# A change to a kernel

A Trainium2 kernel in raw Bass. Each change is traced through the code before it is run; then its result is given, and at the end why.

## The inputs

From the reference program:

~~~python
kernel_name = 'mk_seq_postln_d1_jaxref_r8_49c361'
_drawn_inputs = setup_inputs
def setup_inputs(seed: int=0):
    np.random.seed(seed)
    _w = jnp.asarray
    def _L0_attn_setup():
        import jax, jax.numpy as jnp
        import numpy as np
        N_HEAD = 16
        N_EMBED = 256
        N_BLOCK = 256
        THETA = 10000.0
        def _rope_cos_sin(n_head, head_dim):
            freqs = THETA ** (-(jnp.arange(0, head_dim, 2, dtype=jnp.float32) / head_dim))
            t = jnp.arange(n_head, dtype=jnp.float32)
            ang = jnp.outer(t, freqs)
            return (jnp.cos(ang)[None, :, None, :], jnp.sin(ang)[None, :, None, :])
        def _apply_rope(x, cos, sin):
            B, H, T, hd = x.shape
            xp = x.reshape(B, H, T, hd // 2, 2)
            a, b = (xp[..., 0], xp[..., 1])
            out = jnp.stack([a * cos - b * sin, a * sin + b * cos], axis=-1)
            return out.reshape(B, H, T, hd)
        key = jax.random.key(seed)
        ks = jax.random.split(key, 5)
        E = N_EMBED
        x = jax.random.normal(ks[0], (2, 256, E), dtype=jnp.float32)
        s = 1.0 / np.sqrt(E)
        w_attn = jax.random.normal(ks[1], (E, 3 * E), dtype=jnp.float32) * s
        b_attn = jnp.zeros((3 * E,), dtype=jnp.float32)
        w_proj = jax.random.normal(ks[2], (E, E), dtype=jnp.float32) * s
        b_proj = jnp.zeros((E,), dtype=jnp.float32)
        return {'x': x, 'w_attn': w_attn, 'b_attn': b_attn, 'w_proj': w_proj, 'b_proj': b_proj}
    _L0_attn_in = _L0_attn_setup()
    def _L0_ffn_setup():
        import jax, jax.numpy as jnp
        import numpy as np
        D_MODEL = 256
        FFN = 512
        N_EXPERTS = 8
        TOP_K = 2
        key = jax.random.key(seed)
        k1, k2, k3, k4 = jax.random.split(key, 4)
        scale = 0.02
        hidden_states = jax.random.normal(k1, (4, 128, D_MODEL), dtype=jnp.float32)
        router_w = jax.random.normal(k2, (N_EXPERTS, D_MODEL), dtype=jnp.float32) * scale
        ws = jax.random.normal(k3, (N_EXPERTS, 2 * FFN, D_MODEL), dtype=jnp.float32) * scale
        w2s = jax.random.normal(k4, (N_EXPERTS, D_MODEL, FFN), dtype=jnp.float32) * scale
        return {'hidden_states': hidden_states, 'router_w': router_w, 'ws': ws, 'w2s': w2s}
    _L0_ffn_in = _L0_ffn_setup()
    _d = {'L0_attn_x': _L0_attn_in['x'], 'L0_attn_w_attn': _L0_attn_in['w_attn'], 'L0_attn_b_attn': _L0_attn_in['b_attn'], 'L0_attn_w_proj': _L0_attn_in['w_proj'], 'L0_attn_b_proj': _L0_attn_in['b_proj'], 'L0_ffn_router_w': _L0_ffn_in['router_w'], 'L0_ffn_ws': _L0_ffn_in['ws'], 'L0_ffn_w2s': _L0_ffn_in['w2s']}
    _x0 = _d['L0_attn_x']
    _d['L0_attn_x'] = jax.random.normal(jax.random.fold_in(jax.random.key(seed), 1), (4, 512, 256), dtype=_x0.dtype)
    del _x0
    return _d
def setup_inputs(seed=0):
    import zlib
    import numpy as np
    out = dict(_drawn_inputs(seed))
    spreads = {'L0_attn_b_attn': (0.0, 0.751), 'L0_attn_b_proj': (0.0, 0.1)}
    factors = {'L0_ffn_router_w': 3.812, 'L0_ffn_ws': 3.319, 'L0_ffn_w2s': 3.322}
    for name, (base, spread) in spreads.items():
        noise = np.random.default_rng([zlib.crc32(name.encode()), seed]).standard_normal(out[name].shape)
        drawn = base * np.exp(spread * noise) if base else spread * noise
        out[name] = jnp.asarray(drawn.astype(out[name].dtype))
    for name, factor in factors.items():
        out[name] = (out[name] * factor).astype(out[name].dtype)
    return out
~~~

## The kernel

This version passes the check below. Parts that the changes do not touch are left out, as marked.

~~~python
import concourse.bass as bass
from concourse import mybir
from contextlib import ExitStack
import numpy as np
F32 = mybir.dt.float32
BF16 = mybir.dt.bfloat16
F16 = mybir.dt.float16
I32 = mybir.dt.int32
U32 = mybir.dt.uint32
ALU = mybir.AluOpType
ACT = mybir.ActivationFunctionType
AX = mybir.AxisListType
P = 128
B, T, E = 4, 512, 256
H, HD = 16, 16
NTOK = B * T
# ... lines 17 to 23 left out
QPART = [0, 0, 0, 1, 2, 1]
KPART = [0, 1, 2, 0, 0, 1]
QRUNS = ((0, 0, 1), (1, 0, 1), (2, 0, 3), (5, 1, 1))
KRUNS = ((0, 0, 3), (3, 0, 1), (4, 0, 2))
SK = HD * len(QPART)
MPARTS = 2
SKM = SK + MPARTS * GH
NX, FF, TOPK = 8, 512, 2
REGION = NTOK
NTILES = NTOK * TOPK // P + NX - 1
TRIO = 3
NTAB = P
NLIST = NTILES + TRIO
NEARLY = ((B - 1) * T * TOPK - NX * (P - 1) + P - 1) // P
NLATE = NTILES - NEARLY
NSLOT = P
NCOL = NX * (REGION // P) + NTILES
ROW = E + TOPK
EPS = 1e-5
LOW = -3e38
XSCALE = 2.0 ** 11
WSCALE = 2.0 ** 15
UNIT = FF
# ... lines 47 to 53 stand in the diff
class Tally:
    def __init__(self):
        self.n = 0
    def step(self):
        self.n += 1
        return self.n
def block_kernel(nc, x, xT, w_attn, b_attn, w_proj, b_proj, router_wT, w1T, w2T, cos_sin, cf, cb, kones, tokid, unused, out):
    ctx = ExitStack()
    with ctx:
        def sb(name, shape, dt=F32):
            return ctx.enter_context(nc.sbuf_tensor(name, shape, dt))
        def sem(name):
            return ctx.enter_context(nc.semaphore(name))
        def dram(name, shape, dt):
            return nc.dram_tensor(name, shape, dt, kind="Internal").ap()
        qk_dram = dram("qk_parts", (2, B, NG, PARTS, HD, GH, T), BF16)
        x1_dram = dram("x1_rows", (NTOK + P, ROW), F32)
        acc_dram = dram("sum_rows", (NTOK + P, E), F32)
        W1 = sb("W1", [P, SPARE + NUNIT * UNIT])
        w1h = W1[:, :].bitcast(F16)
        CF = sb("CF", [P, cf.shape[1]])
        ident = CF[:, 0:P]
        iota8, ebase8 = CF[:, 128:136], CF[:, 136:144]
# ... lines 77 to 86 left out
        X1P = X1S[:, :, 0:E].bitcast(F16)
        X1W = X1S[:, :, E:ROW]
        IDH = sb("IDH", [P, P], F16)
# ... lines 90 to 97 left out
        HM, HB, RI, WS2 = (sb(n, [P, NSPLIT]) for n in ("HM", "HB", "RI", "WS2"))
# ... lines 99 to 101 left out
        SW = sb("SW", [P, 1])
        CW = sb("CW", [P, 1])
# ... lines 104 to 106 left out
        KQ = [sb(f"KQ{g}", [P, 2, GH, T], BF16) for g in range(NG)]
        K, Q = ([KQ[g][:, n, :, :] for g in range(NG)] for n in range(2))
        W2 = [KQ[g][:, :, :, :].rearrange("p a h t -> p (a h t)").bitcast(F32) for g in range(2)]
        W2 += [sb(f"W2{g}", [P, NX * E])[:, :] for g in range(2, 4)]
        VA = [sb(f"VA{p}", [P, TT, GH, 2 * HD]) for p in range(2)]
        O = sb("O", [P, T])
        PT = [sb(f"PT{n}", [P, 2 * T]) for n in range(NTG)]
# ... lines 114 to 143 left out
        A16 = sb("A16", [P, TT * TOPK, P], F16)
        B16 = sb("B16", [P, TT * TOPK, P], F16)
        SHIFT = sb("SHIFT", [P, P])
        ACC = sb("ACC", [P, NCOL])
        SLI = sb("SLI", [P, TT, TOPK], I32)
        CODE, BIT = (sb(n, [P, NCOL], I32) for n in ("CODE", "BIT"))
        TD = sb("TD", [P, NCOL, 1 + TOPK], I32)
        TDF = TD[:, :, :].bitcast(F32)
        WA = W1[:, 0:2304].rearrange("p (k f) -> p k f", k=3)
        WR = W1[:, 2304:3840].rearrange("p (k f) -> p k f", k=3)
        RT = W1[:, 3840:4096].rearrange("p (k f) -> p k f", k=2)
        RTMP = W1[:, 4096:5120].rearrange("p (k f) -> p k f", k=4)
        XTB = [W1[:, 5120 + 1024 * n:6144 + 1024 * n].rearrange("p (k t) -> p k t", k=KC) for n in range(B)]
        QF = [W1[:, 9216 + 512 * n:9728 + 512 * n] for n in range(4)]
        R1 = [W1[:, 11264 + 512 * n:11776 + 512 * n] for n in range(4)]
        PB = [W1[:, 13312 + 768 * n:14080 + 768 * n].bitcast(BF16).rearrange("p (r t) -> p r t", r=3) for n in range(4)]
        BC = sb("BC", [P, 4])
        ONE = sb("ONE", [P, 1])
        EX0 = sb("EX0", [P, 1])
        XGR = [Q[3].rearrange("p h t -> p (h t)").bitcast(F32)[:, ROW * n:ROW * n + ROW] for n in range(3)]
        XG = [rows[:, 0:E].bitcast(F16) for rows in XGR]
        XGW = [rows[:, E:ROW] for rows in XGR]
        XGT = [PT[1][:, 256 * n:256 * n + 256].bitcast(F16).rearrange("p (r k t) -> p r k t", r=2, k=KC) for n in range(3)]
        SIL, HH = PT[2][:, 0:512], PT[2][:, 512:1024]
        HT = PT[3][:, 0:512].rearrange("p (k t) -> p k t", k=4)
        YS = [PT[4][:, 256 * n:256 * n + 256] for n in range(3)]
        JUNK = PT[0][:, :]
        HHI, HLO = (PT[0][:, 256 * n:256 * n + 256].bitcast(F16) for n in range(2))
        HTH = PT[0][:, 512:1024].bitcast(F16).rearrange("p (r k t) -> p r k t", r=2, k=FF // P)
        W2H = [VR[:, :, :].rearrange("p n f -> p (n f)")[:, 1024 * k:1024 * k + 1024].bitcast(F16) for k in range(FF // P)]
        W2L = [v.rearrange("p h t -> p (h t)").bitcast(F16) for v in (K[2], Q[2], K[3])]
        W2L += [AO[:, :, :].rearrange("p n f -> p (n f)").bitcast(F16)]
        IDXA = sb("IDXA", [P, NTILES, 1 + TOPK], I32)
        PICK = IDXA[:, :, :].bitcast(F32)
        WT = sb("WT", [P, TOPK])
        WS = sb("WS", [P, NTILES])
        NF = sb("NF", [P, NX])
        GE = sb("GE", [P, NX, 16])
        NT = sb("NT", [P, NX])
        CT = sb("CT", [P, NX])
        FT = sb("FT", [P, NX])
        TAKEN = sb("TAKEN", [P, NX])
        STEPS = sb("STEPS", [P, NX])
        LEFT = sb("LEFT", [P, NX])
        G8 = sb("G8", [P, NX, NX])
        GJ, GP = (XT1[0:1, :, :, :].rearrange("p n k t -> p (n k t)")[:, n * NLIST * NX:(n + 1) * NLIST * NX].rearrange("p (j e) -> p j e", e=NX) for n in range(2))
        EJ = sb("EJ", [1, NLIST])
        PJ = sb("PJ", [1, NLIST])
        RJ = sb("RJ", [1, NLIST])
        PS = ctx.enter_context(nc.psum_tensor("PS", [P, 8, 512], F32))
        bank = [PS[:, n, :] for n in range(8)]
        Sb = [bank[0], bank[1]]
        STb = [PS[:, 2 + 2 * n:4 + 2 * n, :] for n in range(2)]
        Ob = bank[6]
# ... lines 198 to 206 left out
        names = ("S", "Sf", "np", "pool", "qm", "ST", "exp", "pv", "va", "ocp", "ot", "rc", "nrm",
                 "mt", "at", "atc", "ap", "res", "x1", "xb", "tp", "xt", "lgp", "lg", "mc", "rkp", "rk", "mrun", "dve", "dl", "ex",
                 "ab", "tm", "tacc", "dec", "cp", "cnt", "var", "rs", "wts", "tab", "xh", "xl", "sq", "sqp", "f2", "root", "sc", "hi", "lo", "lop",
                 "sq2", "sqp2", "f22", "root2", "sc2", "hi2", "lo2")
# ... lines 211 to 214 left out
        f = {n: sem("c_" + n) for n in ("xt", "xgt", "g", "u", "sil", "h", "th", "ht", "yp", "ys", "ws", "ri", "hhi", "hlo", "ws2", "th2", "hta", "htd")}
        s_g = [sem(f"s_xg{q}") for q in range(TRIO)]
        s_acc = sem("s_acc")
        G, U, XP, HP, YP = bank[0], bank[1], bank[2], bank[3], bank[4]
        XPh = XP.bitcast(F16)
        HPh = [b.bitcast(F16)[:, 0:FF] for b in (HP, bank[5])]
# ... lines 221 to 224 left out
        def rope_views(k):
            pair = WA[:, k, 0:2 * E].rearrange("p (q f two) -> p two q f", two=2, q=2)
            turned = WR[:, k, 0:2 * E].rearrange("p (w two f h) -> p two w h f", two=2, f=HD // 2, h=GH)
            return [[pair[:, n, :, :] for n in range(2)], [turned[:, n, :, :, :] for n in range(2)],
# ... lines 229 to 248 left out
        def _(act):
# ... lines 250 to 259 left out
            def middle_part(b, c):
                act.wait_ge(a["r"], 4 * b + c + 1)
                act.activation(PB[c][:, 1, :], R1[c], ACT.Copy).then_inc(a["m"], 1)
            act.wait_ge(a["bc"], 1)
            for b in range(B):
                for c in range(4):
# ... lines 266 to 272 left out
                    act.activation(PB[c][:, 0, :], QF[c], ACT.Copy).then_inc(a["h"], 1)
# ... lines 274 to 277 left out
        def _(dve):
# ... lines 279 to 293 left out
            for k in range(KC):
# ... lines 295 to 303 left out
                dve.tensor_tensor(reven, heads(tmp[0]), heads(tmp[1]), ALU.subtract)
# ... lines 305 to 308 left out
            (even, odd), (reven, rodd), (cos, sin) = [[v[0:1] for v in pair] for pair in rope_views(KC)]
# ... lines 310 to 313 left out
            dve.tensor_tensor(reven, heads(tmp[0]), heads(tmp[1]), ALU.subtract)
# ... lines 315 to 321 left out
            def last_part(b, c):
                dve.wait_ge(a["m"], 4 * b + c + 1)
                dve.tensor_tensor(PB[c][:, 2, :], R1[c], PB[c][:, 1, :], ALU.subtract).then_inc(a["l"], 1)
            dve.wait_ge(s_bv, 16)
            for b in range(B):
                for c in range(4):
                    dve.wait_ge(a["h"], 4 * b + c + 1)
                    dve.tensor_tensor(R1[c], QF[c], PB[c][:, 0, :], ALU.subtract).then_inc(a["r"], 1)
# ... lines 330 to 412 left out
        TB = bank[5:7]
# ... lines 414 to 422 left out
        def _(sp):
# ... lines 424 to 449 left out
            def load_w2(n):
                sp.dma_start(W2[n], w2T[:, n * NX * E:(n + 1) * NX * E]).then_inc(s_w, 16)
# ... lines 452 to 460 left out
        def _(pool):
# ... lines 462 to 465 left out
            def fill_v(b, k):
# ... lines 467 to 469 left out
                for j in range(TT):
                    last = pool.tensor_copy(VA[g % 2][:, j, :, 0:HD],
                                            VR[:, bass.ds(row * TT + j, 1), g * GH * HD:(g + 1) * GH * HD].rearrange("p o (h d) -> p (o h) d", d=HD))
                last.then_inc(s["va"], 1)
            def maxima(b, g):
# ... lines 475 to 480 left out
                pool.tensor_tensor(part[1], NM[:, 0, :, :], part[0], ALU.subtract).then_inc(s["np"], 1)
# ... lines 482 to 487 left out
            def normal_rows(b, h):
                settle(pool, s["rs"], b * 2 + h + 1)
                for n in (2 * h, 2 * h + 1):
                    last = pool.tensor_scalar(X1[:, n, :], XB[:, n, :], MV[:, n, 0:1], RS[:, n, :], ALU.subtract, ALU.mult)
                last.then_inc(s["x1"], 1)
            def x1_low(b):
                pool.wait_ge(s["x1"], b * 2 + 2)
                pool.wait_ge(s["xh"], b + 1)
                pool.tensor_tensor(X1P[:, :, E:2 * E], X1[:, :, :], X1P[:, :, 0:E], ALU.subtract).then_inc(s["xl"], 1)
# ... lines 497 to 500 left out
            def scales():
# ... lines 502 to 506 left out
                pool.tensor_scalar(CW[:, :], ROOT[1][:, :], 1.0 / (WSCALE * XSCALE), None, ALU.mult).then_inc(s["sc"], 1)
                pool.wait_ge(s["sc"], 2)
            def weights_low(u):
                pool.wait_ge(s["hi"], u + 1)
                link(pool.tensor_scalar(WLO[:, :], W1[:, SPARE + u * UNIT:SPARE + (u + 1) * UNIT], SW[:, :], None, ALU.mult))
                pool.tensor_tensor(w1h[:, (2 * u + 1) * UNIT:(2 * u + 2) * UNIT], WLO[:, :], w1h[:, 2 * u * UNIT:(2 * u + 1) * UNIT],
                                   ALU.subtract).then_inc(s["lop"], 1)
# ... lines 514 to 549 left out
            def pick(j):
                column = pool.value_load(TAB[0:1, 0, j:j + 1], min_val=0, max_val=NCOL - 1)
                pool.tensor_copy(IDXA[:, j, :], TD[:, bass.ds(column, 1), :].rearrange("p o c -> p (o c)")).then_inc(s["cp"], 1)
            def gather(j):
# ... lines 554 to 559 left out
                pool.indirect_dma_start(XGR[q], None, rows, bass.IndirectOffsetOnAxis(ap=IDXA[:, j, 0:1], axis=0)).then_inc(s_g[q], 16)
            def down_scales():
                pool.wait_ge(s["f22"], 1)
# ... lines 563 to 567 left out
            def add_result(j):
                pool.wait_ge(f["ys"], j + 1)
                if j:
                    pool.wait_ge(s_acc, j * 16)
                pool.indirect_dma_start(acc_dram, bass.IndirectOffsetOnAxis(ap=IDXA[:, j, 0:1], axis=0), YS[j % TRIO], None,
# ... lines 573 to 583 left out
            for j in range(NTILES):
# ... lines 585 to 593 left out
                if n < NTILES:
# ... lines 595 to 604 left out
            add_result(NTILES - 1)
        @block.scalar
        def _(act):
            def exps(b, k, n):
# ... lines 609 to 611 left out
                act.activation(PT[n][:, :], STb[slot_of(k, n)].rearrange("p a n -> p (a n)"), ACT.Exp).then_inc(s["exp"], 1)
            def outputs(b, k):
                act.wait_ge(s["pv"], (b * NG + k - 3) * 3 + 3)
                act.activation(O[:, :], Ob, ACT.Copy).then_inc(s["ocp"], 1)
            def ao_columns(b, h, src):
                act.wait_ge(s["at"], b * 2 + h + 1)
                act.activation(XT1[:, 2 * h:2 * h + 2, :, :].rearrange("p n k t -> p (n k t)"), src, ACT.Copy).then_inc(s["atc"], 1)
            def x1_columns(b, h, src):
                act.wait_ge(s["tp"], b * 2 + h + 1)
                act.activation(XT1[:, 2 * h:2 * h + 2, :, :].rearrange("p n k t -> p (n k t)"), src, ACT.Copy, scale=1.0 / XSCALE).then_inc(s["xt"], 1)
# ... lines 622 to 624 left out
            def max_rows(b, k):
                u, g = b * NG + k, (k - 1) % NG
                act.wait_ge(s["mt"], u)
                act.activation(Q[g][SK:SKM, :, :], maxb[SK:SKM, 0:T].unsqueeze(1).broadcast_to([MPARTS * GH, GH, T]),
                               ACT.Copy).then_inc(s["qm"], 1)
            def squares(c):
# ... lines 631 to 633 left out
                act.activation(W1[:, 0:SPARE], W1[:, bass.ds(SPARE + c * 2 * UNIT, 2 * UNIT)], ACT.Square,
                               accum_out=SQ[:, bass.ds(c, 1)]).then_inc(s["sq"], 1)
            def weights_high(units):
                for u in range(*units):
# ... lines 638 to 643 left out
                    act.activation(w1h[:, 2 * u * UNIT:(2 * u + 1) * UNIT], W1[:, SPARE + u * UNIT:SPARE + (u + 1) * UNIT], ACT.Copy,
                                   scale=SW[:, :]).then_inc(s["hi"], 1)
            def x1_high(b):
# ... lines 647 to 649 left out
                act.activation(X1P[:, :, 0:E], X1[:, :, :], ACT.Copy).then_inc(s["xh"], 1)
# ... lines 651 to 654 left out
            def store_x1(b):
                act.wait_ge(s["x1"], b * 2 + 2)
                act.dma_start(acc_dram[bass.ds(b * T, T), :].rearrange("(n p) f -> p n f", p=P), X1[:, :, :]).then_inc(s_x1w, 16)
# ... lines 658 to 692 left out
                step(B, k, tails=False)
            act.activation(EX0[:, :], ONE[:, :], ACT.Silu)
            def columns(j):
                act.wait_ge(f["xt"], j + 1)
                act.activation(XGT[j % TRIO].rearrange("p r k t -> p (r k t)"), XPh[:, 0:2 * E], ACT.Copy).then_inc(f["xgt"], 1)
            def silu(j):
                act.wait_ge(f["g"], j + 1)
                act.activation(SIL, G, ACT.Silu, scale=CW[:, :]).then_inc(f["sil"], 1)
            def result(j):
                act.wait_ge(f["yp"], j + 1)
                act.wait_ge(f["ws"], j + 1)
                if j >= TRIO:
                    act.wait_ge(s_acc, (j - TRIO + 1) * 16)
                act.activation(YS[j % TRIO], YP[:, 0:E], ACT.Copy, scale=WS[:, j:j + 1]).then_inc(f["ys"], 1)
            def down_squares(c):
                act.wait_ge(s["sq2"], c + 1)
                act.activation(JUNK, W2[c // 2][:, c % 2 * 1024:c % 2 * 1024 + 1024], ACT.Square,
                               accum_out=SQ2[:, c:c + 1]).then_inc(s["sq2"], 1)
            def down_high(u):
                act.wait_ge(s["sc2"], 2)
                act.activation(W2H[u // 4][:, u % 4 * 512:u % 4 * 512 + 512], W2[u // 4][:, u % 4 * 512:u % 4 * 512 + 512], ACT.Copy,
                               scale=SW2[:, :]).then_inc(s["hi2"], 1)
            def hidden_high(j):
                i = j - SPLIT_FROM
                act.wait_ge(f["ri"], i + 1)
                act.activation(HHI, HH, ACT.Copy, scale=RI[:, i:i + 1]).then_inc(f["hhi"], 1)
            def hidden_columns(j):
                act.wait_ge(f["th2"], j - SPLIT_FROM + 1)
                act.wait_ge(f["yp"], j)
                act.activation(HTH[:, 0, :, :].rearrange("p k t -> p (k t)"), HPh[0], ACT.Copy).then_inc(f["hta"], 1)
            def split_result(j):
                act.wait_ge(f["yp"], j + 1)
                act.wait_ge(f["ws2"], j - SPLIT_FROM + 1)
                act.wait_ge(s_acc, (j - TRIO + 1) * 16)
                act.activation(YS[j % TRIO], YP[:, 0:E], ACT.Copy, scale=WS2[:, j - SPLIT_FROM:j - SPLIT_FROM + 1]).then_inc(f["ys"], 1)
            columns(0)
            for h in range(2):
                ao_columns(B - 1, h, TB[h])
            for j in range(SPLIT_FROM):
                columns(j + 1)
                silu(j)
                if j:
                    result(j - 1)
                if j == 3:
                    for h in range(2):
                        x1_columns(B - 1, h, TB[h])
                    x1_high(B - 1)
                elif j == 4:
                    store_x1(B - 1)
                elif j == 5:
                    gate_exp(B - 1)
                elif j == 7:
                    store_rows(B - 1)
                if 1 <= j < 1 + N2 // 4:
                    for c in range(2 * (j - 1), 2 * (j - 1) + 2):
                        down_squares(c)
# ... lines 749 to 769 stand in the diff
            def link(ins):
                ins.then_inc(s["dve"], 1)
                settle(dve, s["dve"], t.step())
            def reduces(b, k, n):
                u, p = b * NG + k, k % 2
                settle(dve, s["S"], u * NSG + n + 1)
                if n == 0:
                    after(early(b, k, 2), (dve, s["np"], u - 1))
                for h, i, at in granule(n):
                    w = (i + 1) * P
                    src = Sb[n % 2][:, at:at + w]
                    last = dve.tensor_tensor_reduce(src, src, maskS[:, TT * P - w:], 1.0, LOW, ALU.add, ALU.max, MX[p][:, h, i:i + 1])
                last.then_inc(s["Sf"], 1)
            def normalise(b, k):
                w, g = b * NG + k - 3, (k - 3) % NG
                dve.wait_ge(s["ot"], w + 1)
                dve.reciprocal(RC[:, :, :, :], Ot[:, :, :, HD:HD + 1]).then_inc(s["rc"], 1)
                dve.wait_ge(s["rc"], w + 1)
                if k == 3 and not early(b, k, NG):
                    dve.wait_ge(s["at"], b * 2)
                dve.tensor_tensor(AO[:, :, g * GH * HD:(g + 1) * GH * HD].rearrange("p i (h d) -> p i h d", d=HD), Ot[:, :, :, 0:HD],
                                  RC[:, :, :, :].broadcast_to([P, TT, GH, HD]), ALU.mult).then_inc(s["nrm"], 1)
            def post(b, h, src):
# ... lines 793 to 808 left out
            def route(r, part):
# ... lines 810 to 822 left out
                elif part == 3:
                    settle(dve, s["dve"], done["index"])
                    dve.tensor_tensor(DL[:, :], MVX[:, :, 1], MVX[:, :, 0], ALU.subtract).then_inc(s["dl"], 1)
# ... lines 826 to 863 left out
                elif part == 10:
# ... lines 865 to 867 left out
                    dve.tensor_tensor(C8[:, :, :], SLF[:, :, :], S8[:, :, :], ALU.subtract)
# ... lines 869 to 879 left out
                elif part == 14:
                    src = {B - 2: bank[1], B - 1: TB[0]}.get(r, MISC)[:, 0:P]
# ... lines 882 to 896 left out
            def weights_low(units):
                for u in units:
                    dve.wait_ge(s["hi"], u + 1)
                    dve.scalar_tensor_tensor(w1h[:, (2 * u + 1) * UNIT:(2 * u + 2) * UNIT], W1[:, SPARE + u * UNIT:SPARE + (u + 1) * UNIT], SW[:, :],
                                             w1h[:, 2 * u * UNIT:(2 * u + 1) * UNIT], ALU.mult, ALU.subtract).then_inc(s["lo"], 1)
            def early_table():
# ... lines 903 to 913 left out
                link(dve.tensor_tensor(PJ[:, 0:NEARLY], jidx[0:1, 0:NEARLY], PJ[:, 0:NEARLY], ALU.subtract))
                entries(0, NEARLY)
                link(dve.tensor_tensor(TAKEN[:, :], FT[:, :], CT[:, :], ALU.subtract))
                link(dve.tensor_scalar(TAKEN[:, :], TAKEN[:, :], float(NEARLY), 0.0, ALU.add, ALU.max))
                link(dve.tensor_tensor(TAKEN[:, :], TAKEN[:, :], FT[:, :], ALU.min))
                dve.tensor_tensor(STEPS[:, 0:NX - 1], TAKEN[:, 1:NX], TAKEN[:, 0:NX - 1], ALU.subtract)
# ... lines 920 to 928 left out
            def late_table(part):
# ... lines 930 to 935 left out
                elif part == 1:
                    link(dve.tensor_tensor(LEFT[:, :], NT[:, :], TAKEN[:, :], ALU.subtract))
                    dve.tensor_tensor(NT[:, :], LEFT[:, :], STEPS[:, :], ALU.subtract)
# ... lines 939 to 943 left out
                elif part == 3:
                    link(dve.tensor_tensor(GP[:, 0:NLATE, :], GJ[:, 0:NLATE, :], NT[0:1, :].unsqueeze(1).broadcast_to([1, NLATE, NX]), ALU.mult))
                    link(dve.tensor_reduce(PJ[:, 0:NLATE], GP[:, 0:NLATE, :], AX.X, ALU.add))
                    link(dve.tensor_tensor(PJ[:, 0:NLATE], jidx[0:1, 0:NLATE], PJ[:, 0:NLATE], ALU.subtract))
# ... lines 948 to 950 left out
            def x1_low(b):
                settle(dve, s["xh"], b + 1)
                dve.tensor_tensor(X1P[:, :, E:2 * E], X1[:, :, :], X1P[:, :, 0:E], ALU.subtract).then_inc(s["xl"], 1)
# ... lines 954 to 971 left out
            dve.tensor_copy(IDH[:, :], ident)
# ... lines 973 to 978 left out
            link(dve.tensor_scalar(ACC[:, P:NCOL], ONESF[:, 0:NTILES], DF[:, :], None, ALU.mult))
# ... lines 980 to 993 left out
            def combine_weight(j):
                dve.wait_ge(s_g[j % TRIO], nth(j))
                dve.tensor_tensor_reduce(WT[:, :], XGW[j % TRIO], PICK[:, j, 1:1 + TOPK], 1.0, 0.0, ALU.mult, ALU.add, WS[:, j:j + 1]).then_inc(f["ws"], 1)
            def down_low(u):
                at = slice(u % 4 * 512, u % 4 * 512 + 512)
                dve.wait_ge(s["hi2"], u + 1)
                dve.scalar_tensor_tensor(W2L[u // 4][:, at], W2[u // 4][:, at], SW2[:, :], W2H[u // 4][:, at],
                                         ALU.mult, ALU.subtract).then_inc(s["lo2"], 1)
            def hidden(j):
                i = j - SPLIT_FROM
                combine_weight(j)
                dve.wait_ge(f["sil"], j + 1)
                dve.wait_ge(f["u"], j + 1)
                if i == 0:
                    dve.wait_ge(f["th"], SPLIT_FROM)
                else:
                    dve.wait_ge(f["hlo"], i)
                dve.scalar_tensor_tensor(HH, U, CW[:, :], SIL, ALU.mult, ALU.mult).then_inc(f["h"], 1)
                dve.wait_ge(f["h"], j + 1)
                link(dve.tensor_reduce(HM[:, i:i + 1], HH, AX.X, ALU.max, apply_absolute_value=True))
                link(dve.tensor_scalar(HB[:, i:i + 1], HM[:, i:i + 1], 1e-30, HSCALE, ALU.max, ALU.mult))
                dve.reciprocal(RI[:, i:i + 1], HB[:, i:i + 1]).then_inc(f["ri"], 1)
                dve.wait_ge(f["ws"], j + 1)
                dve.scalar_tensor_tensor(WS2[:, i:i + 1], WS[:, j:j + 1], HB[:, i:i + 1], CC[:, :], ALU.mult, ALU.mult).then_inc(f["ws2"], 1)
            def hidden_low(j):
                i = j - SPLIT_FROM
                dve.wait_ge(f["hhi"], i + 1)
                dve.scalar_tensor_tensor(HLO, HH, RI[:, i:i + 1], HHI, ALU.mult, ALU.subtract).then_inc(f["hlo"], 1)
            def hidden_columns(j):
                dve.wait_ge(f["th2"], j - SPLIT_FROM + 1)
                dve.wait_ge(f["yp"], j)
                dve.tensor_copy(HTH[:, 1, :, :].rearrange("p k t -> p (k t)"), HPh[1]).then_inc(f["htd"], 1)
            for j in range(SPLIT_FROM):
                combine_weight(j)
                if j == 0:
                    post(B - 1, 0, TB[0])
                dve.wait_ge(f["sil"], j + 1)
                dve.wait_ge(f["u"], j + 1)
                if j:
                    dve.wait_ge(f["th"], j)
                dve.scalar_tensor_tensor(HH, U, CW[:, :], SIL, ALU.mult, ALU.mult).then_inc(f["h"], 1)
                if j == 0:
                    post(B - 1, 1, TB[1])
                dve.wait_ge(f["th"], j + 1)
                if j:
                    dve.wait_ge(f["yp"], j)
                dve.tensor_copy(HT.rearrange("p k t -> p (k t)"), HP).then_inc(f["ht"], 1)
                if j == 4:
                    x1_low(B - 1)
                    for part in range(4):
                        route(B - 1, part)
                elif j == 5:
                    for part in range(4, 6):
                        route(B - 1, part)
                elif j == 6:
                    for part in range(6, 11):
                        route(B - 1, part)
                elif j == 7:
                    for part in range(11, 14):
                        route(B - 1, part)
                elif j == 8:
                    route(B - 1, 14)
                    late_table(0)
                elif 9 <= j < 13:
                    if j == 11:
                        route(B - 1, 15)
                    late_table(j - 8)
                if j == 5:
                    dve.wait_ge(s["sqp2"], 1)
                    link(dve.tensor_reduce(F22[0][:, :], TB[1][:, 0:N2 // 2], AX.X, ALU.add))
                    dve.tensor_scalar(F22[1][:, :], F22[0][:, :], 1e-30, None, ALU.max).then_inc(s["f22"], 1)
                if 9 <= j < 9 + N2 // 2:
# ... lines 1066 to 1077 stand in the diff
            def S(b, k, n):
                u, p = b * NG + k, k
                if n == 0:
                    pe.wait_ge(s_kq[k], (b + 1) * (16 * (len(QRUNS) + len(KRUNS))))
                after(early(b, k, 1) and n < 2, (pe, s["Sf"], u * NSG + n - 1))
                dst = Sb[n % 2]
                for h, i, at in granule(n):
                    w = (i + 1) * P
                    last = mm(dst[:, at:at + w], Q[p][0:SK, h, i * P:(i + 1) * P], K[p][0:SK, h, 0:w], start=True, stop=True)
                last.then_inc(s["S"], 1)
            def where(h, j):
                if j == 2:
                    return 4, h // 2, 2 * P * (h % 2)
                return (0 if j == 0 else 2) + h // 2, h % 2, (0, 0, 0, 3 * P)[j]
            def ST(b, k, n):
                v, g = b * NG + k - 2, (k - 2) % NG
                if n == 0:
                    pe.wait_ge(s["qm"], v + 1)
                after(early(b, k, 3) and n < 2, (pe, s["exp"], v * NTG + n - 1))
                for h in range(GH):
                    for j in range(TT):
                        gr, bk, at = where(h, j)
                        if gr != n:
                            continue
                        dst = STb[slot_of(k, n)][:, bk, :]
                        mm(dst[:, at:at + T - j * P], K[g][0:SKM, h, j * P:(j + 1) * P], Q[g][0:SKM, h, j * P:T], start=True, stop=False)
                        last = mm(dst[:, at:at + P], identb, maskT, start=False, stop=True)
                last.then_inc(s["ST"], 1)
            def PV(b, k, n, lag=2):
# ... lines 1107 to 1114 left out
                for j in ((0,), (1, 3), (2,))[n]:
                    for h in range(GH):
                        gr, bk, at = where(h, j)
                        last = mm(Ob[32 * h:32 * h + 32, j * P:T], VA[p][:, j, h, :], PT[gr][:, bk * T + at:bk * T + at + T - j * P],
# ... lines 1119 to 1127 left out
            def outputs_T(b, k, last_reader):
# ... lines 1129 to 1131 left out
                for i in range(TT):
                    last = nc.tensor.transpose(MISC[:, i * P:(i + 1) * P], O[:, i * P:(i + 1) * P], ident)
                last.then_inc(s["ot"], 1)
            def ao_T(b, h, last_reader, dst=MISC):
                if last_reader:
                    pe.wait_ge(*last_reader)
                for n in range(2):
                    for k in range(KC):
                        last = nc.tensor.transpose(dst[:, (n * KC + k) * P:(n * KC + k + 1) * P], AO[:, 2 * h + n, k * P:(k + 1) * P], ident)
                last.then_inc(s["at"], 1)
            def out_proj(b, h, last_reader, dst=MISC):
                pe.wait_ge(*last_reader)
                for n in range(2):
                    for k in range(KC):
                        last = mm(dst[:, n * E:(n + 1) * E], XT1[:, 2 * h + n, k, :], WP[:, k, :], start=(k == 0), stop=(k == KC - 1))
                last.then_inc(s["ap"], 1)
            def x1_T(b, h, last_reader, dst=MISC):
# ... lines 1149 to 1151 left out
                for n in range(2):
                    for k in range(KC):
                        last = nc.tensor.transpose(dst[:, (n * KC + k) * P:(n * KC + k + 1) * P], X1[:, 2 * h + n, k * P:(k + 1) * P], ident)
                last.then_inc(s["tp"], 1)
            def logits(b, last_reader):
                if last_reader:
                    pe.wait_ge(*last_reader)
                for n in range(TT):
                    if n % 2 == 0 and not last_reader:
                        pe.wait_ge(s["xt"], b * 2 + n // 2 + 1)
                    for k in range(KC):
                        last = mm(MISC[:, n * NX:(n + 1) * NX], XT1[:, n, k, :], RW[:, k, :], start=(k == 0), stop=(k == KC - 1))
                last.then_inc(s["lgp"], 1)
            def ranks(b, last_reader):
# ... lines 1166 to 1168 left out
                for n in range(TT):
                    dst = MISC[:, n * NX:(n + 1) * NX]
                    mm(dst, tri, MC[:, n, :], start=True, stop=False)
                    for m in range(n):
                        mm(dst, onesb, MC[:, m, :], start=False, stop=False)
                    last = mm(dst, onesb, MRUN[:, :], start=False, stop=True)
                last.then_inc(s["rkp"], 1)
            def slots(r, dst, reader):
                pe.wait_ge(*reader)
                pe.wait_ge(s["ab"], r + 1)
                for i in range(TT * TOPK):
                    last = mm(dst[:, 0:P], A16[:, i, :], B16[:, i, :], start=(i == 0), stop=(i == TT * TOPK - 1))
                last.then_inc(s["tm"], 1)
            def step(b, k, tails=True, routing=True):
# ... lines 1183 to 1191 left out
                for n in range(NSG):
# ... lines 1193 to 1225 left out
                    if last_steps(b) and (k, n) == END_COUNT_AT:
                        pe.wait_ge(s["mrun"], B)
                        pe.wait_ge(s["Sf"], NU * NSG)
                        mm(bank[0][:, 0:NX], onesb, MRUN[:, :], start=True, stop=True).then_inc(s["cnt"], 1)
# ... lines 1230 to 1236 left out
            for b in range(2, B):
                for k in range(NG):
                    if (b, k) == (2, 0):
                        pe.wait_ge(s["sq"], KC * NX + 1)
                        pe.wait_ge(s["Sf"], b * NG * NSG)
                        mm(bank[0][:, 0:KC * NX], ONESF[:, :], SQ[:, :], start=True, stop=True).then_inc(s["sqp"], 1)
# ... lines 1243 to 1249 left out
            def rows_T(j):
                pe.wait_ge(s_g[j % TRIO], nth(j))
                if j:
                    pe.wait_ge(f["xgt"], j)
                for k in range(2 * KC):
                    last = nc.tensor.transpose(XPh[:, k * P:(k + 1) * P], XG[j % TRIO][:, k * P:(k + 1) * P], IDH[:, :])
                last.then_inc(f["xt"], 1)
            def half(j, e, dst, n, done):
                for k in range(KC):
                    for x_part, w_part in ((0, 0), (0, 1), (1, 0)):
                        at = (e + k * NX) * (4 * UNIT) + (2 * n + w_part) * UNIT
                        last = mm(dst, XGT[j % TRIO][:, x_part, k, :], w1h[:, bass.ds(at, UNIT)], start=(k == x_part == w_part == 0), stop=(k == KC - 1 and x_part == 1))
                last.then_inc(done, 1)
            def gate(j, e):
                pe.wait_ge(f["xgt"], j + 1)
                if j:
                    pe.wait_ge(f["sil"], j)
                half(j, e, G, 0, f["g"])
            def up(j, e):
                if j:
                    pe.wait_ge(f["h"], j)
                half(j, e, U, 1, f["u"])
            def hidden_T(j):
                pe.wait_ge(f["h"], j + 1)
                if j:
                    pe.wait_ge(f["ht"], j)
                for k in range(FF // P):
                    last = nc.tensor.transpose(HP[:, k * P:(k + 1) * P], HH[:, k * P:(k + 1) * P], ident)
                last.then_inc(f["th"], 1)
            def down(j, e):
                pe.wait_ge(f["ht"], j + 1)
                if j:
                    pe.wait_ge(f["ys"], j)
                for k in range(FF // P):
                    last = mm(YP[:, 0:E], HT[:, k, :], W2[k][:, bass.ds(e * E, E)], start=(k == 0), stop=(k == FF // P - 1))
                last.then_inc(f["yp"], 1)
            def split_hidden_T(j):
                i = j - SPLIT_FROM
                if i:
                    pe.wait_ge(f["hta"], i)
                    pe.wait_ge(f["htd"], i)
                else:
                    pe.wait_ge(f["ht"], SPLIT_FROM)
                pe.wait_ge(f["hhi"], i + 1)
                pe.wait_ge(f["hlo"], i + 1)
                for r, part in enumerate((HHI, HLO)):
                    for k in range(FF // P):
                        last = nc.tensor.transpose(HPh[r][:, k * P:(k + 1) * P], part[:, k * P:(k + 1) * P], IDH[:, :])
                last.then_inc(f["th2"], 1)
            def split_down(j, e):
                i = j - SPLIT_FROM
                pe.wait_ge(f["hta"], i + 1)
                pe.wait_ge(f["htd"], i + 1)
                pe.wait_ge(f["ys"], j)
                if i == 0:
                    pe.wait_ge(s["lo2"], N2)
                for k in range(FF // P):
                    for h_part, w_part in ((0, W2H), (0, W2L), (1, W2H)):
# ... lines 1308 to 1313 stand in the diff
            rows_T(0)
            for h in range(2):
                ao_T(r, h, (s["nrm"], NU), TB[h])
            pe.wait_ge(s["lop"], len(POOL_UNITS))
            pe.wait_ge(s["lo"], NUNIT - len(POOL_UNITS))
            e_before = None
            for j in range(SPLIT_FROM):
                e = expert(j)
                gate(j, e)
                rows_T(j + 1)
                if j == 0:
                    out_proj(r, 0, (s["atc"], r * 2 + 1), TB[0])
                up(j, e)
                if j == 0:
                    out_proj(r, 1, (s["atc"], r * 2 + 2), TB[1])
                if j:
                    down(j - 1, e_before)
                if j == 3:
                    for h in range(2):
                        x1_T(r, h, None, TB[h])
                elif j == 4:
                    logits(r, None)
                elif j == 6:
                    ranks(r, (s["lg"], B))
                elif j == 8:
                    slots(r, TB[0], (s["xt"], B * 2))
                    pe.wait_ge(s["rk"], B)
                    pe.wait_ge(s["mrun"], B + 1)
                    mm(MISC[:, 0:NX], onesb, MRUN[:, :], start=True, stop=True).then_inc(s["cnt"], 1)
                if j == 5:
                    pe.wait_ge(s["xt"], B * 2)
                    pe.wait_ge(s["sq2"], N2 // 2 + 1)
                    mm(TB[1][:, 0:N2 // 2], ONESF[:, :], SQ2[:, :], start=True, stop=True).then_inc(s["sqp2"], 1)
                hidden_T(j)
                e_before = e
            experts = [None, e_before]
            for j in range(SPLIT_FROM, NTILES):
                if j == NEARLY:
# ... lines 1352 to 1370 stand in the diff
        s_in, s_out = [sem(f"s_in{c}") for c in range(NCHUNK)], sem("s_out")
        YB = [PT[c // 2][:, c % 2 * CTILES * E:(c % 2 + 1) * CTILES * E].rearrange("p (n f) -> p n f", n=CTILES) for c in range(NCHUNK)]
        END = O[:, :]
        ST = END[:, 0:96].rearrange("p (n k) -> p n k", k=6)
        MVA = END[:, 96:128].rearrange("p (n k) -> p n k", k=2)
        VEA, RSA, NMA = (END[:, 128 + 16 * n:144 + 16 * n].unsqueeze(2) for n in range(3))
        @block.sync
        def _(sp):
            sp.wait_ge(s_acc, 16 * NTILES)
            for q in range(TRIO):
                sp.wait_ge(s_g[q], 16 * (NTILES // TRIO))
            for c in range(NCHUNK):
                sp.dma_start(YB[c], acc_dram[0:NTOK, :].rearrange("(p n) f -> p n f", p=P)[:, c * CTILES:(c + 1) * CTILES, :]).then_inc(s_in[c], 16)
            for c in range(NCHUNK):
                sp.wait_ge(d["out"], c + 1)
                sp.dma_start(out.rearrange("(p n) f -> p n f", p=P)[:, c * CTILES:(c + 1) * CTILES, :], YB[c]).then_inc(s_out, 16)
            sp.wait_ge(s_out, 16 * NCHUNK)
        @block.gpsimd
        def _(pool):
            for c in range(NCHUNK):
                row = slice(c * CTILES, (c + 1) * CTILES)
                pool.wait_ge(d["ve"], c + 1)
                pool.tensor_tensor(RSA[:, row, :], VEA[:, row, :], MHALF[:, :].unsqueeze(1).broadcast_to([P, CTILES, 1]), ALU.pow).then_inc(d["rs"], 1)
# ... lines 1394 to 1417 left out
        def _(act):
            for c in range(NCHUNK):
                act.wait_ge(d["nm"], c + 1)
                for n in range(CTILES):
                    m = c * CTILES + n
                    last = act.activation(YB[c][:, n, :], YB[c][:, n, :], ACT.Identity, bias=NMA[:, m, :], scale=RSA[:, m, :])
# ... lines 1424 to 1448 left out
def kernel(**inputs):
# ... lines 1450 to 1454 left out
    arrays = {
        "x": x, "xT": x.T, "w_attn": a["L0_attn_w_attn"], "b_attn": a["L0_attn_b_attn"], "w_proj": a["L0_attn_w_proj"].reshape(KC, P, E),
        "b_proj": a["L0_attn_b_proj"], "router_wT": a["L0_ffn_router_w"].T,
        "w1T": a["L0_ffn_ws"].transpose(2, 0, 1).reshape(KC, P, NX, 2 * FF).transpose(1, 0, 2, 3).reshape(P, -1),
        "w2T": a["L0_ffn_w2s"].transpose(2, 0, 1).reshape(FF // P, P, NX, E).transpose(1, 0, 2, 3).reshape(P, -1),
# ... lines 1460 to 1468 left out
~~~

## The check

Each version is built for the chip and then run in the instruction-level simulator with its race detector on. The run must end, and the outputs must be finite and agree with the reference within bounds. A version can fail by a data race, a semaphore race, a deadlock, NaN or inf, wrong values, a read of memory that it has not written, or a refusal by the build. The simulator fills memory that was never written with NaN and refuses most reads of bytes that still belong to an earlier tile.

## Change 1, to the kernel above

~~~diff
--- before.py
+++ after.py
@@ -47,7 +47,8 @@
 NUNIT = KC * NX * 2
 SPARE = 2 * UNIT
 SPLIT_FROM = 17
-NSPLIT = NTILES - SPLIT_FROM
+LAST = NTILES - 1
+NSPLIT = LAST - SPLIT_FROM
 HSCALE = 2.0 ** -14
 N2 = FF // P * NX * E // 512
 NSG, NTG = 10, 5
@@ -749,21 +750,23 @@
                 if 7 <= j < 7 + N2 // 2:
                     for u in range(2 * (j - 7), 2 * (j - 7) + 2):
                         down_high(u)
-            for j in range(SPLIT_FROM, NTILES):
+            for j in range(SPLIT_FROM, LAST):
                 act.wait_ge(f["h"], j)
                 silu(j)
+                columns(j + 1)
                 if j == SPLIT_FROM:
                     result(j - 1)
                 elif j >= SPLIT_FROM + 2:
                     split_result(j - 2)
-                if j + 1 < NTILES:
-                    columns(j + 1)
+                hidden_high(j)
                 if j > SPLIT_FROM:
                     hidden_columns(j - 1)
-                hidden_high(j)
-            split_result(NTILES - 2)
-            hidden_columns(NTILES - 1)
-            split_result(NTILES - 1)
+            act.wait_ge(f["h"], LAST)
+            silu(LAST)
+            split_result(LAST - 2)
+            hidden_columns(LAST - 1)
+            split_result(LAST - 1)
+            result(LAST)
         @block.vector
         def _(dve):
             t = Tally()
@@ -1066,12 +1069,20 @@
                     for u in range(2 * (j - 9), 2 * (j - 9) + 2):
                         down_low(u)
             dve.wait_ge(s["sc2"], 2)
-            for j in range(SPLIT_FROM, NTILES):
+            for j in range(SPLIT_FROM, LAST):
                 hidden(j)
                 if j > SPLIT_FROM:
                     hidden_columns(j - 1)
                 hidden_low(j)
-            hidden_columns(NTILES - 1)
+            combine_weight(LAST)
+            dve.wait_ge(f["sil"], LAST + 1)
+            dve.wait_ge(f["u"], LAST + 1)
+            dve.wait_ge(f["hlo"], LAST - SPLIT_FROM)
+            dve.scalar_tensor_tensor(HH, U, CW[:, :], SIL, ALU.mult, ALU.mult).then_inc(f["h"], 1)
+            hidden_columns(LAST - 1)
+            dve.wait_ge(f["th"], SPLIT_FROM + 1)
+            dve.wait_ge(f["yp"], SPLIT_FROM)
+            dve.tensor_copy(HT.rearrange("p k t -> p (k t)"), TB[1]).then_inc(f["ht"], 1)
         @block.tensor
         def _(pe):
             mm = nc.tensor.matmul
@@ -1308,6 +1319,18 @@
                         last = mm(YP[:, 0:E], HTH[:, h_part, k, :], w_part[k][:, bass.ds(e * E, E)],
                                   start=(k == 0 and h_part == 0 and w_part is W2H), stop=(k == FF // P - 1 and h_part == 1))
                 last.then_inc(f["yp"], 1)
+            def last_hidden_T():
+                pe.wait_ge(f["h"], NTILES)
+                pe.wait_ge(s["f22"], 1)
+                for k in range(FF // P):
+                    last = nc.tensor.transpose(TB[1][:, k * P:(k + 1) * P], HH[:, k * P:(k + 1) * P], ident)
+                last.then_inc(f["th"], 1)
+            def last_down(e):
+                pe.wait_ge(f["ht"], SPLIT_FROM + 1)
+                pe.wait_ge(f["ys"], LAST)
+                for k in range(FF // P):
+                    last = mm(YP[:, 0:E], HT[:, k, :], W2[k][:, bass.ds(e * E, E)], start=(k == 0), stop=(k == FF // P - 1))
+                last.then_inc(f["yp"], 1)
             pe.wait_ge(s["tab"], 1)
             pe.wait_ge(s_w, 16 * (FF // P))
             pe.wait_ge(s["exp"], NU * NTG)
@@ -1352,19 +1375,19 @@
                     pe.wait_ge(s["tab"], 2)
                 e = expert(j)
                 gate(j, e)
+                if j < LAST:
+                    rows_T(j + 1)
+                up(j, e)
                 if j == SPLIT_FROM:
                     down(j - 1, experts[1])
                 elif j >= SPLIT_FROM + 2:
                     split_down(j - 2, experts[0])
-                if j + 1 < NTILES:
-                    rows_T(j + 1)
-                up(j, e)
                 if j > SPLIT_FROM:
                     split_hidden_T(j - 1)
                 experts = [experts[1], e]
-            split_down(NTILES - 2, experts[0])
-            split_hidden_T(NTILES - 1)
-            split_down(NTILES - 1, experts[1])
+            last_hidden_T()
+            split_down(LAST - 1, experts[0])
+            last_down(experts[1])
         d = {n: sem("d_" + n) for n in ("stat", "var", "ve", "rs", "nm", "out")}
         CTILES = 2
         NCHUNK = NTT // CTILES
~~~

### Trace

1. The diff, hunk by hunk.
- Constants: NTILES = 4096/128 + 7 = 39, LAST = 38, NSPLIT falls from 22 to 21, so HM, HB, RI and WS2 have 21 columns.
- Scalar queue: `columns(j + 1)` moves before the result call, and `hidden_high(j)` moves before `hidden_columns(j - 1)`. Tile 38 ends in `result(LAST)`. Buffers: XGT, YS, HHI, HTH, SIL.
- Vector queue: tile 38 writes HH without HM/RI, then copies TB[1] to HT.
- Tensor helpers: `last_hidden_T` writes TB[1], and `last_down` reads HT and W2. They use f["th"], f["ht"], f["ys"] and f["yp"].
- Tensor loop: `rows_T(j + 1)` and `up(j)` move ahead of the down product. The tail is `last_hidden_T`, `split_down(37)`, `last_down`.

2. Column range. The split loops run j = 17..37, so i = 0..20, which fits 21 columns. `split_result(37)` reads WS2 column 20. Tile 38 uses WS column 38 of 39. All indices are in bounds.

3. Counts for the last tile. The early loop leaves f["th"] = f["ht"] = 17. `last_hidden_T` makes th 18, which the vector queue awaits as `SPLIT_FROM + 1`. The HT copy makes ht 18, which `last_down` awaits. The `h` increment for tile 38 gives 39 = NTILES. The `yp` count reaches 38 after `split_down(37)` and 39 after `last_down`. `result(38)` wants yp 39, ws 39 and s_acc 36*16. These agree.

4. Do the experts match? Entering trip j the list is [e(j-2), e(j-1)]. At j = 19 `split_down(17, experts[0])` uses e17. After j = 38 the list is [e37, e38], used for tiles 37 and 38. Correct.

5. Are W2 and HT still valid for tile 38? W2[0] and W2[1] lie in KQ[0] and KQ[1]; the other two have tensors of their own. W2H lies in VR and W2L in K[2], Q[2], K[3] and AO, while XGR lies in Q[3]. None covers W2. HT is PT[3][:,0:512]. Its previous reader is `down(16)`, which raises yp to 17, and the copy waits `f["yp"], SPLIT_FROM`. It stays intact.

6. Does TB[1], bank 6, have an unfinished reader? The F22 reduction reads it. It is linked before the op that raises `f22`, and `last_hidden_T` waits for f22 >= 1. The x1 columns reader precedes the sqp2 product through xt >= B*2. HH is fp32, ident is fp32 and the 512 columns fill one bank exactly. Closed.

7. HH at tile 38. The vector queue waits hlo >= 21, which comes from `hidden_low(37)`. That op itself waited hhi >= 21, so the readers of HH for tile 37 are done. SIL and U are covered by sil 39 and u 39. Closed.

8. Moved `columns(j + 1)`. For j = 17 it writes XGT[0], last read by gate/up(15). The scalar queue has waited h >= 17, hence u >= 17, and the Trainium skill's TensorE page has matmuls complete in program order, so up(15) is done. XPh: `rows_T(j+1)` waits xgt >= j+1, which follows `columns(j)`. The data is ordered.

9. Could the earlier `rows_T(j + 1)` deadlock? It needs gather(j+1), and the down product of j-2 now comes later. The offset of n and the place of `add_result` inside the gpsimd loop are in lines left out, so that link cannot be traced. With a lead of three tiles, gather(j+1) would need nothing from tile j-2.

10. Moved `hidden_high(j)`: is HHI still protected from being overwritten? HHI is one buffer, PT[0][:,0:256]. Its last reader for tile j-1 is `split_hidden_T(j - 1)`, which transposes `part` over `(HHI, HLO)` and then raises `f["th2"]`. Before the change the scalar queue ran `hidden_columns(j - 1)`, with `act.wait_ge(f["th2"], j - SPLIT_FROM)` in effect, ahead of `hidden_high(j)`. That wait now comes after the write.

11. Trip j = 18 by hand. Tensor queue: gate(18), rows_T(19), up(18), then `split_hidden_T(17)`, which waits ht 17, hhi 1 and hlo 1 and reads HHI. Scalar queue: h >= 18, silu(18), columns(19), no result call, then `hidden_high(18)`, which waits only `f["ri"], 2` and writes HHI.

12. Does ri = 2 imply th2 = 1? The vector queue reaches it in `hidden(18)`: ws, sil >= 19, u >= 19, hlo >= 1, h, then the links. `hidden_columns(17)` with the vector queue's own th2 wait comes after `hidden(18)`. u = 19 comes from up(18), which is ahead of the transposes in the tensor queue and says nothing about them. The scalar waits xt >= 20 and g >= 19 also come from instructions ahead of the transposes. No chain leads from th2 = 1 to this write.

13. Middle trip j = 25 adds `split_result(23)`, which waits yp >= 24, raised by `split_down(23)`. That product is still ahead of `split_hidden_T(24)`, so it does not cover the HHI read. The s_acc wait at (23-3+1)*16 covers still older tiles. At j = 37, `split_hidden_T(36)` meets `hidden_high(37)` in the same way. The gap exists for j = 18..37.

14. HLO by comparison: `hidden_low(j)` stays after the vector queue's `hidden_columns(j - 1)` and its th2 wait, so only HHI is exposed. HTH half 0 is still written after th2 and yp >= j, with the helper called on j-1 waiting yp >= j-1. That covers the previous split_down.

15. Weighing. The last tile's new fp32 path closes in its counts and buffers. The deadlock question of step 9 shows no fault in the printed lines. The HHI write by ScalarE against TensorE's transposes of the previous tile has no ordering, on the first trip where it can occur and twenty times in all. Overlapping could also corrupt values, but the unordered accesses should be reported first. The forecast is a data race on HHI.

Verdict before the run: it fails with a data race (chance of passing: 4 in 100).

### Result

The version failed with a data race.

~~~text
RaceCondition: Single-core race (core 0)
WRITE(PT0) without proper synchronization with prior op READ(PT0) which is PE instruction #1885, but this WRITE is only synchronized with PE instructions through #1884.
Prior Instruction I-8328 :  PE Matmult wait:S[c_hlo]>=1 out=[dt.float16@PS_set+3072:[[8192, 128], [1, 128]]] in=[dt.float16@IDH_set:[[128, 128], [1, 128]], dt.float16@PT0_set:[[2048, 128], [1, 128]]] start_tensor_calc=True stop_tensor_calc=True is_transpose=True tile_size=(128, 128) tile_position=(0, 0) 
Current Instruction I-2697 : ACT Activation wait:S[c_ri]>=2 out=[dt.float16@PT0_set:[[2048, 128], [1, 512]]] in=[dt.float32@PT2_set+512:[[1024, 128], [1, 512]], 0, dt.float32@RI_set+1:[[21, 128], [1, 1]], 0] func=ActivationFunctionType.Copy  update:S[c_hhi]++1
~~~

## Trying a fix

Steps 10 to 12 found this fault. The message's READ(PT0) by PE #1885 is tile 17's transpose, and I-2697, waiting `c_ri` >= 2, is `hidden_high(18)`. A repair can make that write wait `f["th2"]` >= i, while keeping the new order.

~~~diff
--- before.py
+++ after.py
@@ -716,4 +716,6 @@
             def hidden_high(j):
                 i = j - SPLIT_FROM
+                if i:
+                    act.wait_ge(f["th2"], i)
                 act.wait_ge(f["ri"], i + 1)
                 act.activation(HHI, HH, ACT.Copy, scale=RI[:, i:i + 1]).then_inc(f["hhi"], 1)
~~~

Count i of `th2` covers the transposes of tile j-1, so HHI is free when `hidden_high(j)` writes it. Those transposes need only `hhi` and `hlo` of tile j-1 and results raised in earlier scalar trips, so the wait closes no cycle. The remaining risk is step 9: from trip 19 on, `rows_T(j + 1)` precedes `split_down(j - 2)`, and a gather ordered behind `add_result(j - 2)` would deadlock. A lead of three tiles makes that unlikely. Chance of passing: 87 in 100.

The patched version passed the check.

The passed run bears out the added `th2` wait and settles step 9's doubt, which the forecast weighed by guessing at left-out gpsimd lines; it was not run on a chip. The patch cures the fault. It gives up any overlap of `hidden_high(j)` with the transposes of tile j-1. The forecast's "need only" is false: `pe.wait_ge(f["htd"], i)` and `pe.wait_ge(f["ht"], SPLIT_FROM)` await the vector queue, and `rows_T(j + 1)` awaits a gather.

## Why change 1 failed

A buffer may be overwritten only after its last reader on another engine has finished, and a chain of waits must order the write behind that reader; the writing queue may wait for the reader's signal itself or for a later one that implies it. `HHI` is such a buffer. Before change 1 the wait on `f["th2"]` inside `hidden_columns(j - 1)` stood ahead of the write. The Trainium skill's architecture page calls unsynchronised concurrent access to the same memory a real hazard, so a chip could transpose tile 18's data as tile 17's (not run).

The trace in hindsight. The forecast of a data race on `HHI` was right. Steps 10 to 12 decided it. The count holds: j = 18..37 is twenty exposed writes, none at j = 17 because no earlier tile has read `HHI`. Step 9 rested on left-out gpsimd lines, and its deadlock doubt is settled by the patched version, which keeps the same tensor order. Its remark that gather(j+1) would need nothing from tile j-2 is false: `XGR` has three buffers, so gather(j+1) overwrites the rows of tile j-2 and must come after `rows_T(j - 2)` and `combine_weight(j - 2)` have read them. What it need not await is the down product of that tile. Step 14's finding that `HLO` was covered agrees with the code: the vector queue's `hidden_columns(j - 1)` still precedes `hidden_low(j)`.

To carry over. When a call is moved earlier on one engine's queue, list the waits inside the calls it now passes, and check whether any guarded a buffer that the moved call overwrites while another engine may still read it.
